# A change to a kernel

A Trainium2 kernel in raw Bass. Each change is traced through the code before it is run; then its result is given, and at the end why.

## The inputs

From the reference program:

~~~python
kernel_name = 'mk_prb_d2_jaxref_r4_e6f30c'
~~~

The reference program's inputs, by name, type and shape:

~~~text
L0_attn_x: float32 [8, 512, 256]
L0_attn_Wq: float32 [256, 1024]
L0_attn_bq: float32 [1024]
L0_attn_Wk: float32 [256, 1024]
L0_attn_bk: float32 [1024]
L0_attn_Wv: float32 [256, 1024]
L0_attn_bv: float32 [1024]
L0_attn_Wo: float32 [1024, 256]
L0_attn_bo: float32 [256]
L0_ffn_weight_int8: int8 [256, 256]
L0_ffn_weight_scale: float32 [256, 1]
L0_ffn_bias: float32 [256]
L1_attn_compare_left: float32 [256, 64]
L1_attn_compare_right: float32 [256, 64]
L1_attn_threshold: float32 [1]
L1_attn_gate_bias: float32 [1]
L1_ffn_W_r: float32 [256, 256]
L1_ffn_W_k: float32 [256, 256]
L1_ffn_W_v: float32 [256, 256]
L1_ffn_mu_r: float32 [256]
L1_ffn_mu_k: float32 [256]
~~~

## The kernel

This version passes the check below. Parts that the changes do not touch are left out, as marked.

~~~python
import concourse.bass as bass
from concourse import mybir
from contextlib import ExitStack
NB = 8
SQ = 512
D = 256
H = 16
L = 64
P = 128
NT = SQ // P
KT = D // P
NP = H // 2
# ... lines 13 to 15 left out
AHEAD = 5
# ... lines 17 to 22 left out
G_Q, G_K, G_V, G_O, G_L, G_R, G_WR, G_WK, G_WV = range(9)
NG = 9
PAIR = {G_Q: slice(1, 3), G_K: slice(0, 4, 3)}
HL = L // 2
C_QK = 0
C_V = C_QK + KT * NP * D
C_O = C_V + KT * H * L
C_LR = C_O + NP * D
C_WR = C_LR + KT * 4 * L
C_WK = C_WR + KT * D
C_WV = C_WK + KT * D
C_END = C_WV + KT * D
V_BV, V_BO, V_FB, V_FS, V_MUR, V_MUK, V_END = 0, 8, 10, 12, 14, 16, 18
def build(nc, x_d, weights_d, w8_d, bqk_d, vec_d, thr_d, gate_d, tab_d, out_d):
# ... lines 37 to 45 left out
    with ctx:
        def sb(name, shape, dt):
            return ctx.enter_context(nc.sbuf_tensor(name, shape, dt))
        def sem(name):
            return ctx.enter_context(nc.semaphore(name))
        x_sb = sb("x_sb", [P, NB * NT, D], f32)
# ... lines 52 to 54 left out
        w8 = sb("w8", [P, KT, D], bf16)
# ... lines 56 to 65 left out
        fbow = sb("fbow", [P, D], f32)
        wsxw = sb("wsxw", [P, D], f32)
# ... lines 68 to 70 left out
        nbx = sb("nbx", [P, NB * NT], f32)
# ... lines 72 to 90 left out
        arena = sb("arena", [P, ARENA], f32)
# ... lines 92 to 101 left out
        WST_AT = OTH_AT + NO * SQ + KT * SQ + KT * SQ // 2 + 2 * D
# ... lines 103 to 126 left out
        fft = carve(2 * D)
        wst_qk = pr_all[:, 0:C_V]
        tabraw = ptf_all[:, 0:2 * SQ].rearrange("p (a s) -> p a s", a=2)
        w8st = ptf_all[:, 2 * SQ:2 * SQ + 2 * KT * D].bitcast(i32)
        wst_v = oth_all[:, 0:C_O - C_V]
        wst_r = carve(C_LR - C_O)
        xn1 = [a[:, C_O - C_V:].rearrange("p (t d) -> p t d", t=NT) for a in (oth_all, otl_all)]
# ... lines 134 to 136 left out
        def columns(b):
# ... lines 138 to 141 left out
            return columns_of(oth_all[:, C_O - C_V:] if b == NB - 1 else xqf_all)
# ... lines 143 to 146 left out
        xn3 = carve(NT * D).rearrange("p (t d) -> p t d", t=NT)
        xn3h = [carve(NT * D, f16).rearrange("p (t d) -> p t d", t=NT) for _ in range(2)]
        xn3l = [carve(NT * D, f16).rearrange("p (t d) -> p t d", t=NT) for _ in range(2)]
# ... lines 150 to 167 left out
        kkh = carve(KT * SQ, f16).rearrange("p (k s) -> p k s", k=KT)
        kkl = carve(KT * SQ, f16).rearrange("p (k s) -> p k s", k=KT)
        y3 = carve(KT * SQ).rearrange("p (w s) -> p w s", w=2)
        carve = carver(WST_AT)
        kr = carve(KT * SQ).rearrange("p (k s) -> p k s", k=KT)
        kk = carve(KT * SQ).rearrange("p (k s) -> p k s", k=KT)
        st3 = sb("st3", [P, NT, 6], f32)
        mv3 = sb("mv3", [P, NB * NT, 2], f32)
        nw3 = sb("nw3", [P, 3, NB * NT], f32)
        nm3 = sb("nm3", [P, 2, NT], f32)
        x_loaded = [sem(f"x_loaded{b}") for b in range(NB)]
        wqk_loaded = sem("wqk_loaded")
        wv_loaded = sem("wv_loaded")
        wo_loaded = sem("wo_loaded")
        wr_loaded = sem("wr_loaded")
        tab_loaded = sem("tab_loaded")
        b_loaded = sem("b_loaded")
        c_loaded = sem("c_loaded")
        vec_loaded = sem("vec_loaded")
        stored = [sem(f"stored{u}") for u in range(2)]
# ... lines 188 to 193 stand in the diff
        xtl_done = sem("xtl_done")
        x_sent = [sem(f"x_sent{u}") for u in range(2)]
        x_in = [sem(f"x_in{u}") for u in range(2)]
        diag_done = sem("diag_done")
        rows_mm = sem("rows_mm")
        amax_done = sem("amax_done")
        wmax_done = sem("wmax_done")
        omax_done = sem("omax_done")
        ones_set = sem("ones_set")
        spread_out = sem("spread_out")
        spread_in = sem("spread_in")
        wt_mm = sem("wt_mm")
        gdiag_done = sem("gdiag_done")
        wall_done = sem("wall_done")
        dset = sem("dset")
        qk_hi = sem("qk_hi")
        qk_lo = sem("qk_lo")
        wv_hi = sem("wv_hi")
        wv_lo = sem("wv_lo")
        wo_hi = sem("wo_hi")
# ... lines 214 to 216 left out
        w8_done = sem("w8_done")
# ... lines 218 to 306 left out
        wv_h = wh[:, C_V:C_O].rearrange("p (k n c) -> p k n c", k=KT, n=NP)
        wv_l = wl[:, C_V:C_O].rearrange("p (k n c) -> p k n c", k=KT, n=NP)
        wo_h = wh[:, C_O:C_LR].rearrange("p (n c) -> p n c", n=NP)
        wo_l = wl[:, C_O:C_LR].rearrange("p (n c) -> p n c", n=NP)
        lr_h = wh[:, C_LR:C_WR].rearrange("p (k a c) -> p k a c", k=KT, a=2)
        lr_l = wl[:, C_LR:C_WR].rearrange("p (k a c) -> p k a c", k=KT, a=2)
        def ffn_w(w, c):
            return w[:, c:c + KT * D].rearrange("p (k c) -> p k c", k=KT)
# ... lines 315 to 319 left out
        def staged(g):
            if g in (G_Q, G_K):
                return wst_qk.rearrange("p (a q c) -> p a q c", q=4, c=L)[:, :, PAIR[g], :]
            if g in (G_L, G_R):
                return wst_r[:, 0:C_WR - C_LR].rearrange("p (k a c) -> p k a c", k=KT, a=2)[:, :, g - G_L:g - G_L + 1, :]
            a = {G_V: wst_v, G_O: wst_r, G_WR: wst_r[:, C_WR - C_LR:C_WK - C_LR],
                 G_WK: wst_r[:, C_WK - C_LR:C_WV - C_LR], G_WV: wst_r[:, C_WV - C_LR:C_END - C_LR]}[g]
# ... lines 327 to 336 left out
        def wgroup(w, g):
            if g in (G_Q, G_K):
                return w[:, C_QK:C_V].rearrange("p (a q c) -> p a q c", q=4, c=L)[:, :, PAIR[g], :]
            if g in (G_L, G_R):
                return w[:, C_LR:C_WR].rearrange("p (k a c) -> p k a c", k=KT, a=2)[:, :, g - G_L:g - G_L + 1, :]
            a, b = {G_V: (C_V, C_O), G_O: (C_O, C_LR), G_WR: (C_WR, C_WK), G_WK: (C_WK, C_WV),
                    G_WV: (C_WV, C_END)}[g]
            return w[:, a:b].unsqueeze(1).unsqueeze(1)
        spread = wl[:, C_LR:C_LR + 2 * 5 * P].bitcast(f32)
        pj, wo, sx, sy, sz, pt0, pt1, ob = banks
        def two_rows(a):
            return a[:].unsqueeze(1).broadcast_to([P, 2, D])
        def o_bank(f):
            return wo if f < AHEAD else pj
        s_tile = {3: sx[:, 0:512], 0: sy[:, 0:128], 2: sy[:, 128:512], 1: sz[:, 0:256]}
        S_BANK = {1: 1, 0: 2, 2: 2, 3: 3}
        def made(per, n, k=0):
            return per * n + k + 1 if n >= 0 else 0
        def absent3(n):
            return not 0 <= n < NB
        @block.sync
        def _(sp):
            def load_rows(b):
                sp.dma_start(x_sb[:, b * NT:(b + 1) * NT, :], x_v[:, b * NT:(b + 1) * NT, :]).then_inc(x_loaded[b], 16)
            load_rows(0)
            sp.dma_start(vec[:], vec_d).then_inc(vec_loaded, 16)
            for k in range(KT):
                half = slice(k * C_V // KT, (k + 1) * C_V // KT)
                sp.dma_start(wst_qk[:, half], weights_d[:, half]).then_inc(wqk_loaded, 16)
            sp.dma_start(tabraw[:], tab_d).then_inc(tab_loaded, 16)
            b4 = bqk_d.rearrange("(q p c e r) -> r q p c e", q=NQ, p=2, c=4, e=2)
            for h in range(4):
                for a, c in ((0, 1 + h % 2), (1, 3 * (h % 2))):
# ... lines 370 to 385 stand in the diff
                sp.wait_ge(xth_done, KT * b + KT)
                sp.dma_start(xscr[b, 0], columns(b)[0]).then_inc(x_sent[b % 2], 16)
                sp.wait_ge(xtl_done, KT * b + KT)
                sp.dma_start(xscr[b, 1], columns(b)[1]).then_inc(x_sent[b % 2], 16)
            def fetch_columns(b):
                u = b % 2
                sp.wait_ge(x_sent[u], 32 * (NB // 2 - 1))
                sp.wait_ge(v_mm, NP * (b - 1))
                sp.wait_ge(xq_step, 3 * (b - 2) + 1)
                for c in range(2):
                    sp.dma_start(xs[u][c][:], xscr[b, c]).then_inc(x_in[u], 16)
            def move_queries(quad, par):
                f = 2 * quad
                after(sp, q_in[par], 64 * (quad // 2))
                for piece, tile, made_by, sent in ((0, hi_e, hie_done, hie_sent), (1, hi_o, hio_done, hio_sent),
                                                   (2, lo_e, loe_done, loe_sent), (3, lo_o, loo_done, loo_sent)):
                    sp.wait_ge(made_by, f + 1)
                    sp.dma_start(scr[par, 0, piece], tile).then_inc(sent, 16)
                after(sp, s_done, 12 * (quad - 1))
                for piece, sent in enumerate((hie_sent, hio_sent, loe_sent, loo_sent)):
                    sp.wait_ge(sent, 16 * (f + 1))
# ... lines 407 to 431 left out
            for quad in range(NB * NQ):
# ... lines 433 to 454 left out
                if quad == 7:
                    sp.wait_ge(wo_lo, 4)
                    sp.dma_start(wst_r, weights_d[:, C_LR:C_END]).then_inc(wr_loaded, 16)
            for b in range(NB):
                for u in range(2):
                    rows = slice(b * NT + 2 * u, b * NT + 2 * u + 2)
                    after(sp, o3_done, made(2, b, u))
                    sp.dma_start(out_v[:, rows, :], x_sb[:, rows, :]).then_inc(stored[u], 16)
# ... lines 463 to 465 left out
        def _(pool):
# ... lines 467 to 470 left out
            for m in (ident, identb):
                pool.affine_select(out=m[:], in_=m[:], compare_op=ALU.not_equal, fill=1.0, base=0,
                                   pattern=[[-1, P]], channel_multiplier=1).then_inc(consts, 1)
            pool.affine_select(out=maskb[:], in_=maskb[:], compare_op=ALU.is_ge, fill=MASKED, base=0,
# ... lines 475 to 479 left out
            for g, by, dsts in ((G_Q, L ** -0.5, (cosq, sinq)), (G_K, 1.0, (cosk, sink))):
# ... lines 481 to 514 left out
            def add_bias(b, h):
                if b == 0 and h == 0:
                    pool.wait_ge(fb_done, 1)
                tiles = x_sb[:, b * NT + 2 * h:b * NT + 2 * h + 2, :]
                pool.tensor_tensor(tiles, tiles, two_rows(fbow), ALU.add).then_inc(fb_done, 1)
            def add_ffn(b, h):
                pool.wait_ge(f_done, 2 * b + h + 1)
                pool.wait_ge(fb_done, 2 * b + h + 2)
                tiles = x_sb[:, b * NT + 2 * h:b * NT + 2 * h + 2, :]
                pool.tensor_tensor(tiles, tiles, fft.rearrange("p (t d) -> p t d", t=2), ALU.add).then_inc(fx_done, 1)
            def ring(n):
                b, r = n // NP - 1, n % NP
                normalise(n, 1, n % 2)
                rotate(n + AHEAD - 1)
                low_e(n + AHEAD - 1)
                low_o(n + AHEAD - 1)
# ... lines 531 to 535 left out
                elif b >= 0 and r % 4 == 1 and n > NP + 1:
                    add_ffn(b, r // 4)
            for n in range(-AHEAD, NR):
# ... lines 539 to 558 left out
            def add_gated(n, w):
# ... lines 560 to 564 left out
                tiles = x_sb[:, n * NT + 2 * w:n * NT + 2 * w + 2, :]
                pool.tensor_tensor(tiles, tiles, y3[:, w].rearrange("p (t d) -> p t d", t=2), ALU.add).then_inc(yx_done, 1)
# ... lines 567 to 582 left out
                mix_before(n + 2, 1)
                add_gated(n, 1)
                mix_before(n + 2, 2)
            pool.wait_ge(xf3_zero, 1)
            mix_before(0, 0)
            mix_before(0, 1)
            for h in range(2):
                add_ffn(NB - 1, h)
            mix_before(0, 2)
            for n in range(-1, NB):
                body3(n, n % 2)
        @block.scalar
        def _(act):
            act.wait_ge(consts, 6)
            act.activation(nm3[:, 0, 0:1], ident[:, 0:1], ACT.Exp)
            def columns_high(b, k):
                act.wait_ge(xt1_done, KT * b + k + 1)
                if 3 <= b < NB - 1:
                    act.wait_ge(x_sent[(b - 1) % 2], 32 * ((b - 1) // 2))
                if b == NB - 1:
                    act.wait_ge(amax_done, b)
# ... lines 604 to 621 stand in the diff
            for g in (G_Q, G_K):
# ... lines 623 to 632 stand in the diff
                    act.wait_ge(setup_done, 3)
                    for c in (2 * n - 12, 2 * n - 11):
                        part = slice(c * SQ, (c + 1) * SQ)
                        act.activation(wh[:, C_O:C_LR][:, part], wst_r[:, part], ACT.Copy, scale=inv[:, G_O:G_O + 1]).then_inc(wo_hi, 1)
                elif 24 <= n < 24 + NG - G_L:
                    act.wait_ge(setup_done, 4)
                    weights_high(G_L + n - 24, wr_hi)
            def high_e(f):
                if no_phase(f):
                    return
                act.wait_ge(r0_done, f + 1)
                after(act, hie_sent, 16 * f)
                act.activation(hi_e, r_e, ACT.Copy).then_inc(hie_done, 1)
            def high_o(f):
                if no_phase(f):
                    return
                act.wait_ge(r1_done, f + 1)
                after(act, hio_sent, 16 * f)
                act.activation(hi_o, r_o, ACT.Copy).then_inc(hio_done, 1)
            def v_whole(n):
                if absent(n):
                    return
                act.wait_ge(v_mm, n + 1)
                act.activation(vf.rearrange("p t c -> p (t c)"), pj[:], ACT.Copy).then_inc(vf_done, 1)
            def exps(n, h, par, tiles):
# ... lines 658 to 660 left out
                for i in tiles:
                    act.wait_ge(max_done, 4 * (2 * n + h) + {1: 1, 0: 3, 2: 3, 3: 4}[i])
                    act.activation(pr[slot][:, OFF[i]:OFF[i + 1]], s_tile[i], ACT.Exp, bias=nm[:, slot, i:i + 1],
                                   accum_out=sm[:, slot, i:i + 1]).then_inc(exp_done, 1)
            def pt_whole(n, j, h=0):
# ... lines 666 to 668 left out
                act.activation(ptf[h][:, TOFF[j]:TOFF[j + 1]], (pt0, pt1)[h][:, 0:P * (NT - j)], ACT.Copy).then_inc(ptf_done[h], 1)
            def out_high(n):
# ... lines 671 to 676 left out
                act.activation(oth[:, n % NO], ob[:], ACT.Identity, bias=bvs[:, n % NP:n % NP + 1]).then_inc(oth_done, 1)
            def ring(n):
# ... lines 679 to 683 left out
                high_e(n + AHEAD - 1)
# ... lines 685 to 687 left out
                high_o(n + AHEAD - 1)
                pt_whole(n, 1)
                exps(n + 1, 0, e, (3,))
                if 0 <= n < NB - 1:
                    normal_rows(n + 1, (0,))
# ... lines 693 to 696 left out
                if 0 <= n < NB - 1:
                    normal_rows(n + 1, (1,))
# ... lines 699 to 702 left out
                if 0 <= n < NB - 1:
                    normal_rows(n + 1, (2, 3))
            for n in range(-AHEAD, NR + 1):
                ring(n)
            def rows_high(n, par):
# ... lines 708 to 711 left out
                act.activation(xn3h[par], xn3, ACT.Copy).then_inc(xn3h_done, 1)
            def xt_high(n, k):
# ... lines 714 to 717 left out
                act.activation(xt3h[:, k, :], banks[2 + k][:], ACT.Copy).then_inc(xt3h_done, 1)
            def xt_whole(n, k):
# ... lines 720 to 722 left out
                act.activation(xf3[:, k, 1:SQ + 1], banks[2 + k][:], ACT.Copy).then_inc(xf3_done, 1)
            def side_high(n, s):
# ... lines 725 to 728 left out
                act.activation((ls3, rh3)[s], banks[2 + s][:], ACT.Copy).then_inc(lrh_done, 1)
            def exp3(n, i, par):
# ... lines 731 to 734 left out
                act.activation(pr3[:, par, i, :], banks[2 + i % 2][:], ACT.Exp, bias=nb3[:, par, i:i + 1], scale=sc_c[:, 0:1],
                               accum_out=sm3[:, par, i:i + 1]).then_inc(exp3_done, 1)
            def pt3_high(n, j):
# ... lines 738 to 741 left out
                act.activation(pt3h[:, j, :], banks[j % 2][:], ACT.Copy).then_inc(pt3h_done, 1)
            def mix_high(n, a):
# ... lines 744 to 747 left out
                act.activation(mixh[:, a, :], mix[:, a, :], ACT.Copy).then_inc(mixh_done, 1)
            def receptance_tanh(n, k, par):
# ... lines 750 to 753 left out
                act.activation(rg[par][:, k, :], banks[6 + k][:], ACT.Tanh, scale=sc_hr[:, 0:1]).then_inc(er_done, 1)
            def key_relu(n, k):
# ... lines 756 to 758 left out
                act.activation(kr[:, k, :], banks[6 + k][:], ACT.Relu, scale=sc[:, G_WK:G_WK + 1]).then_inc(kr_done, 1)
            def key_square(n, k):
# ... lines 761 to 764 left out
                act.activation(kk[:, k, :], kr[:, k, :], ACT.Square).then_inc(kk_done, 1)
            def key_high(n, k):
# ... lines 767 to 770 left out
                act.activation(kkh[:, k, :], kk[:, k, :], ACT.Copy).then_inc(kkh_done, 1)
# ... lines 772 to 802 left out
        def _(dve):
# ... lines 804 to 809 left out
            def root_guess(s, base, var, y0, t1):
                dve.tensor_scalar(t1, var, EPS, None, ALU.add).then_inc(s, 1)
                dve.wait_ge(s, base + 1)
                dve.tensor_scalar(y0.bitcast(u32), t1.bitcast(u32), 1, None, ALU.logical_shift_right).then_inc(s, 1)
                dve.wait_ge(s, base + 2)
                dve.tensor_scalar(y0.bitcast(i32), y0.bitcast(i32), -1.0, float(0x5F3759DF), ALU.mult, ALU.add).then_inc(s, 1)
                dve.wait_ge(s, base + 3)
            def root_step(s, base, r, y0, t1, t2):
                dve.tensor_tensor(t2, y0, y0, ALU.mult).then_inc(s, 1)
                dve.wait_ge(s, base + 4 + 3 * r)
                dve.scalar_tensor_tensor(out=t2, in0=t2, scalar=-0.5, in1=t1, op0=ALU.mult, op1=ALU.mult).then_inc(s, 1)
                dve.wait_ge(s, base + 5 + 3 * r)
                dve.scalar_tensor_tensor(out=y0, in0=t2, scalar=1.5, in1=y0, op0=ALU.add, op1=ALU.mult).then_inc(s, 1)
                dve.wait_ge(s, base + 6 + 3 * r)
            STAT_STEPS = 2 * NT
            ROOT_STEPS = 3 + 3 * NEWTON
            def statistics(tile, turn):
                base = STAT_STEPS * turn
                for c in range(NT):
                    dve.bn_stats(st3[:, c, :], x_sb[:, tile + c, :]).then_inc(st3_step, 1)
                for c in range(NT):
                    dve.wait_ge(st3_step, base + c + 1)
                    dve.sem_inc(dve_passed, 1)
                    dve.bn_aggr(mv3[:, tile + c, :], st3[:, c, :]).then_inc(st3_step, 1)
                dve.wait_ge(st3_step, base + STAT_STEPS)
            def roots(tiles, turn, parts=range(NEWTON + 1)):
                y0, t1, t2 = nw3[:, 0, tiles], nw3[:, 1, tiles], nw3[:, 2, tiles]
                for part in parts:
                    if part == 0:
                        root_guess(d1, turn * ROOT_STEPS, mv3[:, tiles, 1], y0, t1)
                    else:
                        root_step(d1, turn * ROOT_STEPS, part - 1, y0, t1, t2)
            def normal_rows(b, out, done, count):
                for c in range(NT):
                    last = dve.tensor_scalar(out[:, c, :], x_sb[:, b * NT + c, :],
                                             mv3[:, b * NT + c, 0:1], nw3[:, 0, b * NT + c:b * NT + c + 1],
                                             ALU.subtract, ALU.mult)
                last.then_inc(done, count)
            def row_sums(b):
                dve.wait_ge(x_loaded[b], 16)
                statistics(b * NT, b)
            def inverse_roots(batches, turn):
                tiles = slice(batches.start * NT, batches.stop * NT)
                roots(tiles, turn)
                dve.scalar_tensor_tensor(out=nbx[:, tiles], in0=mv3[:, tiles, 0], scalar=-1.0, in1=nw3[:, 0, tiles],
                                         op0=ALU.mult, op1=ALU.mult).then_inc(roots_done, 1)
            def row_maximum(b):
                dve.wait_ge(xn1_done, NT * (b + 1))
                dve.tensor_reduce(amax[:, b:b + 1], xn1[b % 2], AX.XY, ALU.max, apply_absolute_value=True).then_inc(amax_done, 1)
# ... lines 859 to 865 left out
            def over_partitions(count, turn):
                dve.wait_ge(wt_mm, turn + 1)
                link(dset, dve.tensor_reduce(gmax[0:count], ob[0:count, 0:P], AX.X, ALU.max))
                dve.tensor_scalar(gdiag[0:count, 0:count], ident[0:count, 0:count], gmax[0:count, 0:1], None,
                                  ALU.mult).then_inc(gdiag_done, 1)
# ... lines 871 to 886 left out
            def weights_low(g, hi, done):
                dve.wait_ge(*hi)
                dve.scalar_tensor_tensor(out=wgroup(wl, g), in0=staged(g), scalar=inv[:, g:g + 1], in1=wgroup(wh, g),
                                         op0=ALU.mult, op1=ALU.subtract).then_inc(done, 1)
            def pairs_low(g, e):
                for i, (src, (high, low)) in enumerate(halves(g)):
                    if i // 2 == e:
                        dve.wait_ge(qk_hi, 4 * (g - G_Q) + i + 1)
                        for head in range(2):
                            last = dve.scalar_tensor_tensor(out=low[:, :, head], in0=src[:, :, head], scalar=inv[:, g:g + 1],
                                                            in1=high[:, :, head], op0=ALU.mult, op1=ALU.subtract)
                last.then_inc(qk_lo, 1)
            def bias_rows():
                dve.wait_ge(consts, 6)
                dve.wait_ge(vec_loaded, 16)
                link(dset, dve.tensor_tensor(fbo[:], vec[:, V_BO:V_BO + KT], vec[:, V_FB:V_FB + KT], ALU.add))
                for k in range(KT):
                    dve.tensor_scalar(diag[:, k], ident[:], fbo[:, k:k + 1], None, ALU.mult)
                    last = dve.tensor_scalar(diag[:, KT + k], ident[:], vec[:, V_FS + k:V_FS + k + 1], None, ALU.mult)
                last.then_inc(diag_done, 1)
            dve.memset(ones[:], 1.0).then_inc(ones_set, 1)
# ... lines 908 to 915 stand in the diff
                columns_low(0, k)
            over_partitions(2, 0)
            weight_scale(slice(G_Q, G_V), 0)
            dve.wait_ge(b_loaded, 16 * 16)
            for g in (G_Q, G_K):
                dve.tensor_scalar(bcol[:, :, g - G_Q], bcol[:, :, g - G_Q], inv[:, g:g + 1], None, ALU.mult)
            pairs_low(G_Q, 0)
            pairs_low(G_Q, 1)
            def normalised(n):
                if absent3(n):
                    return
                after(dve, tr3_mm, made(2, n - 1, 1))
                after(dve, xn3l_done, made(1, n - 1))
                normal_rows(n, xn3, xn3_done, 1)
            def early(n):
                if n == NR - 2:
# ... lines 932 to 956 stand in the diff
                dve.scalar_tensor_tensor(out=wl[:, C_O:C_LR][:, part], in0=wst_r[:, part], scalar=inv[:, G_O:G_O + 1],
                                         in1=wh[:, C_O:C_LR][:, part], op0=ALU.mult, op1=ALU.subtract).then_inc(wo_lo, 1)
            def part_maximum(c):
                dve.wait_ge(wo_loaded, 16)
                dve.tensor_reduce(omax[:, c:c + 1], wst_r[:, c * SQ:(c + 1) * SQ], AX.X, ALU.max,
                                  apply_absolute_value=True).then_inc(omax_done, 1)
            def first_gap(n):
                if 0 <= n < NB:
                    row_maximum(n)
                if n == NB - 1:
                    dve.wait_ge(amax_done, NB)
                    dve.tensor_reduce(xmax1[:], amax[:], AX.X, ALU.max).then_inc(xm_done, 1)
                elif n == 8:
                    low_part(0)
                elif n == 9:
                    quantise(0, 1)
                elif n == 10:
                    low_part(2)
                elif n == 20:
                    column_maximum(slice(G_L, NG), 4)
# ... lines 977 to 983 stand in the diff
                    part_maximum(n + 1)
                elif n == 5:
                    column_maximum(slice(G_O, G_L), 2)
                    weight_scale(slice(G_O, G_L), 2)
                    dve.tensor_tensor(sc_vo[:], sc[:, G_V:G_V + 1], sc[:, G_O:G_O + 1], ALU.mult)
                elif n == 8:
                    low_part(1)
                elif n == 9:
                    quantise(0, 2)
                elif n == 10:
                    low_part(3)
                elif 13 <= n < 17:
                    if n == 13:
                        dve.wait_ge(wr_loaded, 16)
                        weight_maximum(slice(G_L, G_WR))
                    else:
                        weight_maximum(slice(G_WR + n - 14, G_WR + n - 13))
                elif n == 20:
                    weight_scale(slice(G_L, NG), 4)
                elif n == 21:
                    dve.scalar_tensor_tensor(out=sc_c[:], in0=sc[:, G_L:G_L + 1], scalar=D ** -0.5, in1=sc[:, G_R:G_R + 1],
                                             op0=ALU.mult, op1=ALU.mult)
                    dve.tensor_scalar(sc_hr[:], sc[:, G_WR:G_WR + 1], 0.5, None, ALU.mult)
                elif n == 22:
                    link(dset, dve.tensor_tensor(thr_c[:], inv[:, G_L:G_L + 1], inv[:, G_R:G_R + 1], ALU.mult))
                    dve.scalar_tensor_tensor(out=thr_c[:], in0=thr_c[:], scalar=D ** 0.5, in1=thr[:], op0=ALU.mult, op1=ALU.mult)
                elif n == 23:
                    dve.tensor_scalar(sc_hv[:], sc[:, G_WV:G_WV + 1], 0.5, None, ALU.mult)
                    dve.tensor_scalar(omu[:], vec[:, V_MUR:V_MUR + 4], -1.0, 1.0, ALU.mult, ALU.add)
# ... lines 1013 to 1019 stand in the diff
                elif n == 9:
                    quantise(0, 3)
            def input_scale():
                dve.wait_ge(spread_in, 16 * 2)
                link(dset, dve.tensor_reduce(xscale[:], spread[:, 0:P], AX.X, ALU.max))
                link(dset, dve.tensor_scalar(xscale[:], xscale[:], 1.0 / 127.0, EPS, ALU.mult, ALU.max))
                link(dset, dve.reciprocal(rscale[:], xscale[:]))
                dve.wait_ge(fb_done, 1)
                link(dset, dve.tensor_scalar(wsxw[:], wsxw[:], xscale[:, 0:1], None, ALU.mult))
            def even_terms(f):
                if no_phase(f):
                    return
                odd, quad = f % 2, f // 2 % NQ
                bias, (c, z) = bcol[:, quad, odd, 0:1], ((cosq, sinq), (cosk, sink))[odd]
                dve.wait_ge(e_mm, f + 1)
                if f < 2:
                    dve.wait_ge(tab_done, f + 1)
                after(dve, r0_done, f)
                dve.scalar_tensor_tensor(out=t_ec, in0=pj[:], scalar=bias, in1=c[:], op0=ALU.add, op1=ALU.mult)
                after(dve, r1_done, f)
                dve.scalar_tensor_tensor(out=t_es, in0=pj[:], scalar=bias, in1=z[:], op0=ALU.add, op1=ALU.mult).then_inc(te_done, 1)
            def odd_terms(f):
# ... lines 1042 to 1044 left out
                bias, (c, z) = bcol[:, quad, odd, 1:2], ((cosq, sinq), (cosk, sink))[odd]
                dve.wait_ge(o_mm, f + 1)
                src = o_bank(f)[:]
                dve.scalar_tensor_tensor(out=t_os, in0=src, scalar=bias, in1=z[:], op0=ALU.add, op1=ALU.mult)
                dve.scalar_tensor_tensor(out=t_oc, in0=src, scalar=bias, in1=c[:], op0=ALU.add, op1=ALU.mult).then_inc(to_done, 1)
            def maxima(n, h, par, tiles):
# ... lines 1051 to 1053 left out
                for i in tiles:
# ... lines 1055 to 1073 left out
            def quantise(b, step):
# ... lines 1075 to 1080 left out
                elif step == 1:
                    dve.wait_ge(xq_step, 3 * b + 1)
                    dve.tensor_scalar(xqf, xqf, rscale[:, 0:1], 127.0, ALU.mult, ALU.min).then_inc(xq_step, 1)
                elif step == 2:
                    dve.wait_ge(xq_step, 3 * b + 2)
                    dve.tensor_scalar(xqf, xqf, -128.0, MAGIC, ALU.max, ALU.add).then_inc(xq_step, 1)
                else:
                    dve.wait_ge(xq_step, 3 * b + 3)
                    if b == 0:
                        dve.wait_ge(x_sent[0], 32 * (NB // 2 - 1))
                    dve.tensor_scalar(xq, xqf, MAGIC, None, ALU.subtract).then_inc(xq_done, 1)
            def ffn_part(b, h, bank):
                dve.wait_ge(f_mm, 2 * b + h + 1)
                after(dve, fx_done, 2 * b + h)
                dve.tensor_tensor(fft.rearrange("p (t d) -> p t d", t=2), bank[:].rearrange("p (t d) -> p t d", t=2), two_rows(wsxw),
                                  ALU.mult).then_inc(f_done, 1)
            def residual(b, h, bank):
                dve.wait_ge(wo_mm, 16 * b + 8 * h + 8)
                dve.wait_ge(fx_done, 2 * b + h + 1)
                tiles = x_sb[:, b * NT + 2 * h:b * NT + 2 * h + 2, :]
                dve.scalar_tensor_tensor(out=tiles, in0=bank[:].rearrange("p (t d) -> p t d", t=2), scalar=sc_vo[:, 0:1], in1=tiles,
# ... lines 1102 to 1108 stand in the diff
                maxima(n + 1, 0, e, (1,))
                out_low(n - 1)
                first_gap(n)
                maxima(n + 1, 0, e, (0, 2))
                pt_whole(n, 0)
                if n == NP + 2 or tail and r % 4 == 0 and n > NP:
                    ffn_part(b - 1, r // 4, wo)
                maxima(n + 1, 0, e, (3,))
                if 1 <= n < NB:
                    columns_low(n, 0)
                pt_whole(n, 1)
                second_gap(n)
                even_terms(n + AHEAD)
                inverse(n + 1, 0, e)
                maxima(n + 1, 1, e, (1,))
                pt_whole(n, 2)
                maxima(n + 1, 1, e, (0, 2))
                if 1 <= n < NB:
                    columns_low(n, 1)
                maxima(n + 1, 1, e, (3,))
                pt_whole(n, 3)
                odd_terms(n + AHEAD)
# ... lines 1131 to 1139 left out
            for n in range(-AHEAD, NR):
# ... lines 1141 to 1155 left out
            def top(n, p, par):
# ... lines 1157 to 1161 left out
                two = slice(2 * p, 2 * p + 2)
# ... lines 1163 to 1194 left out
            def final(n, w, par):
# ... lines 1196 to 1199 left out
                for t in range(2):
                    i = 2 * w + t
                    tile = x_sb[:, n * NT + i, :]
                    last = dve.scalar_tensor_tensor(out=tile, in0=banks[4 + w][:, t * D:(t + 1) * D], scalar=rc3[:, par, i:i + 1],
# ... lines 1204 to 1248 left out
            roots(slice((NB - 2) * NT, NB * NT), 3)
# ... lines 1250 to 1252 left out
        def _(pe):
            pe.wait_ge(consts, 6)
            def columns_of_rows(b, k):
                pe.wait_ge(xn1_done, NT * (b + 1))
                after(pe, xtl_done, KT * (b - 1) + KT + k if b else 0)
                dst = banks[2 + k] if b == 0 else wo
                for c in range(NT):
                    last = pe.transpose(dst[:, c * P:(c + 1) * P], xn1[b % 2][:, c, k * P:(k + 1) * P], ident[:])
# ... lines 1261 to 1263 left out
            def weight_maxima(groups, turn):
                pe.wait_ge(wmax_done, groups.stop)
                maxima_across(wmax, groups, turn)
            def maxima_down(groups, turn):
                count = groups.stop - groups.start
                pe.wait_ge(gdiag_done, turn + 1)
                pe.matmul(ob[:, P:P + count], ones[0:count, :], gdiag[0:count, 0:count], start=True, stop=True).then_inc(wall_done, 1)
            def fill(count):
                for _ in range(count):
                    pe.matmul(sx[:, 0:P], identb[:], maskb[:], start=True, stop=True)
# ... lines 1274 to 1281 left out
            weight_maxima(slice(G_Q, G_V), 0)
            maxima_down(slice(G_Q, G_V), 0)
            fill(36)
# ... lines 1285 to 1304 left out
            def evens(f):
                if no_phase(f):
                    return
                after(pe, te_done if f < AHEAD else to_done, f)
                after(pe, vf_done, f - AHEAD + 1)
                quad_block(f, 0)
            def odds(f):
                if no_phase(f):
                    return
                if f < AHEAD:
# ... lines 1315 to 1318 left out
            def v(n):
# ... lines 1320 to 1323 left out
                if no_phase(n + AHEAD - 1):
                    after(pe, vf_done, n)
                else:
                    pe.wait_ge(to_done, n + AHEAD)
                if n == 0:
                    pe.wait_ge(wv_lo, 1)
# ... lines 1330 to 1336 left out
            def scores(n, h, tiles):
# ... lines 1338 to 1341 left out
                if h == 0 and tiles[0] == 1 and hh == 0:
                    pe.wait_ge(q_in[par], 64 * (n // 4 + 1))
                    pe.wait_ge(k_in[par], 96 * (n // 4 + 1))
                after(pe, exp_done, 4 * g - 4 + {1: 1, 0: 3, 3: 4}[tiles[0]])
                for i in tiles:
# ... lines 1347 to 1374 left out
            def attended(b, h, pairs, bank):
                for p in pairs:
                    if b == 0 and h == 0:
                        pe.wait_ge(wo_lo, p // 2 + 1)
                    slot = (NP * b + p) % NO
                    pe.wait_ge(otl_done, NP * b + p + 1)
                    if p == 0:
                        pe.wait_ge(f_done, 2 * b + h + 1)
                    for t in range(2):
                        rows = slice((2 * h + t) * P, (2 * h + t + 1) * P)
                        for a, (o, w) in enumerate(((oth, wo_h), (oth, wo_l), (otl, wo_h))):
                            last = pe.matmul(bank[:, t * D:(t + 1) * D], o[:, slot, rows], w[:, p, :],
                                             start=(p == 0 and a == 0 and t == 0), stop=(p == NP - 1 and a == 2 and t == 1),
                                             skip_group_check=True)
                    last.then_inc(wo_mm, 1)
            def ffn(b, h, bank):
                pe.wait_ge(xq_done, b + 1)
                after(pe, x1_done, 2 * b + (h if bank is wo else 0))
                if b == 0 and h == 0:
                    pe.wait_ge(w8_done, 1)
                    pe.wait_ge(xtl_done, KT * NB)
                for t in range(2):
# ... lines 1397 to 1402 stand in the diff
                v(n)
                pt(n, 0, 0, o)
                scores(n + 1, 0, (0, 2))
                if n == NP + 2:
                    ffn(0, 0, wo)
                elif n == NP + 3:
                    attended(0, 0, (3, 4), wo)
                elif n > NP + 1:
                    if r % 4 == 0:
                        ffn(b, r // 4, wo)
                    else:
                        attended(b, r // 4, (2 * (r % 4),), wo)
                if 1 <= n < NB:
                    columns_of_rows(n, 0)
                pt(n, 0, 1, o)
# ... lines 1418 to 1431 stand in the diff
                elif n == NP + 3:
                    attended(0, 0, (5, 6, 7), wo)
                elif n > NP + 1:
                    attended(b, r // 4, (0, 1) if r % 4 == 0 else (2 * (r % 4) + 1,), wo)
                if 1 <= n < NB:
                    columns_of_rows(n, 1)
                pt(n, 2, 0, o)
                pt(n, 2, 1, o)
                scores(n + 1, 1, (0, 2))
                pt(n, 3, 0, o)
# ... lines 1442 to 1447 stand in the diff
            def ffn3(w_at, hi, lo, c):
                wh_, wl_ = ffn_w(wh, w_at), ffn_w(wl, w_at)
                cols = slice(c * P, (c + 1) * P)
                return [q for k in range(KT) for q in ((wh_[:, k, cols], hi(k)), (wh_[:, k, cols], lo(k)),
                                                       (wl_[:, k, cols], hi(k)))]
            def bank_free(users):
                for s, per, n, k in users:
                    if not absent3(n):
                        after(pe, s, made(per, n, k))
                        return
            def turn(n, k, *users):
                if absent3(n):
                    return
                after(pe, xn3_done, made(1, n))
                bank_free(users)
                for c in range(NT):
                    last = pe.transpose(banks[2 + k][:, c * P:(c + 1) * P], xn3[:, c, k * P:(k + 1) * P], ident[:])
                last.then_inc(tr3_mm, 1)
            def sides(n, s, *users):
                if absent3(n):
                    return
# ... lines 1469 to 1482 left out
            def rows_product(bank, w, parts, inc):
                for t in range(2):
                    rows = slice((2 * w + t) * P, (2 * w + t + 1) * P)
                    for a, (lhs, rhs) in enumerate(parts):
                        last = pe.matmul(bank[:, t * D:(t + 1) * D], lhs[:, rows], rhs, start=(t == 0 and a == 0),
# ... lines 1488 to 1520 left out
            def av3(n, j, par):
# ... lines 1522 to 1527 left out
                for a, (pp, vv) in enumerate(((pt3h, xn3h[par]), (pt3h, xn3l[par]), (pt3l, xn3h[par]))):
                    for t in range(NT):
                        last = pe.matmul(banks[4 + t // 2][:, t % 2 * D:(t % 2 + 1) * D], pp[:, j, t * P:(t + 1) * P], vv[:, j],
# ... lines 1531 to 1582 left out
def kernel(**inputs):
# ... lines 1584 to 1601 left out
    arrays = {
        "x": a["L0_attn_x"].reshape(NB * SQ, D), "weights": weights, "w8": w8, "bqk": bqk, "vec": vec,
# ... lines 1604 to 1608 left out
    out = nc.dram_tensor("out", (NB * SQ, D), mybir.dt.float32, kind="ExternalOutput").ap()
    build(nc, *args, out)
    r = run_bass_kernel_spmd(nc, [{"in_" + k: v for k, v in arrays.items()}], core_ids=[0])
    return r.results[0]["out"].reshape(NB, SQ, D)
~~~

## The check

Each version is built for the chip and then run in the instruction-level simulator with its race detector on. The run must end, and the outputs must be finite and agree with the reference within bounds. A version can fail by a data race, a semaphore race, a deadlock, NaN or inf, wrong values, a read of memory that it has not written, or a refusal by the build. The simulator fills memory that was never written with NaN and refuses most reads of bytes that still belong to an earlier tile. The race detector takes semaphore waits and drains, with what follows from them, as order. Queue order serves between TensorE's matmuls and transposes, except in the row-tile case below; on another engine it does not order a compute instruction's write after an earlier compute instruction's read, whatever the distance. It also counts as data races, when nothing orders them, two engines on one PSUM bank and 32-partition quadrant, reads included; two matmuls from different row tiles of one tiling mode into one bank and quadrant; and two Pool instructions in which different Q7 cores both read or both write the same 16 partitions, the cores being counted from each operand's start partition. A wait on an engine's compute instruction covers its earlier compute instructions. Most reads of SBUF or PSUM bytes last written under another tensor's name are refused, padding included.

## Change 1, to the kernel above

~~~diff
--- before.py
+++ after.py
@@ -188,6 +188,8 @@
         consts = sem("consts")
         d1 = sem("d1")
         roots_done = sem("roots_done")
+        act_step = sem("act_step")
+        act_stats = sem("act_stats")
         xn1_done = sem("xn1_done")
         xt1_done = sem("xt1_done")
         xth_done = sem("xth_done")
@@ -370,16 +372,15 @@
                     for e in range(2):
                         sp.dma_start(bcol[h * HL:(h + 1) * HL, :, a, e], b4[:, :, h // 2, c, e],
                                      allow_slow_non_contiguous=True).then_inc(b_loaded, 16)
+            load_rows(3)
+            load_rows(4)
             sp.dma_start(wst_v, weights_d[:, C_V:C_O]).then_inc(wv_loaded, 16)
-            load_rows(1)
-            load_rows(2)
+            for b in (1, 5, 2, 6, 7):
+                load_rows(b)
             sp.dma_start(w8st, w8_d.bitcast(i32)).then_inc(c_loaded, 16)
-            load_rows(3)
-            sp.dma_start(wst_r, weights_d[:, C_O:C_LR]).then_inc(wo_loaded, 16)
             sp.dma_start(thr[:], thr_d.partition_broadcast(P)).then_inc(c_loaded, 16)
             sp.dma_start(gate[:], gate_d.partition_broadcast(P)).then_inc(c_loaded, 16)
-            for b in range(4, NB):
-                load_rows(b)
+            sp.dma_start(wst_r, weights_d[:, C_O:C_LR]).then_inc(wo_loaded, 16)
             def store_columns(b):
                 if not 2 <= b < NB:
                     return
@@ -604,18 +605,34 @@
                 src = banks[2 + k] if b == 0 else wo
                 act.activation(columns(b)[0][:, k], src[:], ACT.Copy).then_inc(xth_done, 1)
             def normal_rows(b, tiles):
-                act.wait_ge(roots_done, 2)
+                act.wait_ge(roots_done, 2 if b > 0 else 1)
                 after(act, amax_done, b - 1)
                 after(act, xt1_done, KT * (b - 1))
                 for c in tiles:
                     t = b * NT + c
                     act.activation(xn1[b % 2][:, c, :], x_sb[:, t, :], ACT.Identity, bias=nbx[:, t:t + 1],
                                    scale=nw3[:, 0, t:t + 1]).then_inc(xn1_done, 1)
+            def row_sums(b):
+                tiles, base = range(b * NT, b * NT + NT), (2 * NT + 2) * (b - 3)
+                all_tiles = slice(b * NT, b * NT + NT)
+                act.wait_ge(x_loaded[b], 16)
+                for t in tiles:
+                    act.activation(xn1[1][:, t % NT, :], x_sb[:, t, :], ACT.Identity, accum_out=nw3[:, 1, t:t + 1]).then_inc(act_step, 1)
+                act.wait_ge(act_step, base + NT)
+                act.activation(nbx[:, all_tiles], nw3[:, 1, all_tiles], ACT.Copy, scale=-1.0 / D).then_inc(act_step, 1)
+                act.wait_ge(act_step, base + NT + 1)
+                for t in tiles:
+                    act.activation(xn1[1][:, t % NT, :], x_sb[:, t, :], ACT.Square, bias=nbx[:, t:t + 1],
+                                   accum_out=nw3[:, 2, t:t + 1]).then_inc(act_step, 1)
+                act.wait_ge(act_step, base + 2 * NT + 1)
+                act.activation(mv3[:, all_tiles, 0], nw3[:, 1, all_tiles], ACT.Copy, scale=1.0 / D).then_inc(act_step, 1)
+                act.activation(mv3[:, all_tiles, 1], nw3[:, 2, all_tiles], ACT.Copy, scale=1.0 / D).then_inc(act_stats, 1)
             def weights_high(g, done):
                 act.activation(wgroup(wh, g), staged(g), ACT.Copy, scale=inv[:, g:g + 1]).then_inc(done, 1)
             act.wait_ge(rows_mm, 1)
             act.activation(fbow[:], ob[:, 0:D], ACT.Copy)
             act.activation(wsxw[:], ob[:, D:2 * D], ACT.Copy).then_inc(fb_done, 1)
+            normal_rows(0, range(NT))
             for k in range(KT):
                 columns_high(0, k)
             act.wait_ge(setup_done, 1)
@@ -623,10 +640,15 @@
                 for src, (high, low) in halves(g):
                     act.activation(high, src, ACT.Copy, scale=inv[:, g:g + 1]).then_inc(qk_hi, 1)
             def later_weights(n):
-                if n == 1 - AHEAD:
+                if n == -AHEAD:
+                    row_sums(3)
+                    row_sums(4)
+                elif -AHEAD < n < 3 - AHEAD:
+                    row_sums(n + AHEAD + 4)
+                elif n == 3 - AHEAD:
+                    row_sums(7)
                     act.wait_ge(c_loaded, 16 * 3)
                     act.activation(w8[:], w8st.rearrange("p (k c w) -> p k c w", k=KT, w=2)[:, :, :, 0], ACT.Copy).then_inc(w8_done, 1)
-                elif n == 3 - AHEAD:
                     act.wait_ge(setup_done, 2)
                     weights_high(G_V, wv_hi)
                 elif n in (6, 7):
@@ -908,8 +930,6 @@
             bias_rows()
             row_sums(0)
             inverse_roots(slice(0, 1), 0)
-            dve.wait_ge(roots_done, 1)
-            normal_rows(0, xn1[0], xn1_done, NT)
             dve.wait_ge(wqk_loaded, 32)
             weight_maximum(slice(G_Q, G_V))
             for k in range(KT):
@@ -932,25 +952,18 @@
                     dve.wait_ge(r1_done, NPH)
                     normalised(0)
                 elif n == -AHEAD:
+                    pairs_low(G_K, 0)
+                    pairs_low(G_K, 1)
+                elif n == 1 - AHEAD:
                     dve.wait_ge(wv_loaded, 16)
                     weight_maximum(slice(G_V, G_O))
                     row_sums(1)
-                    pairs_low(G_K, 0)
-                    pairs_low(G_K, 1)
-                elif n == 1 - AHEAD:
+                elif n == 2 - AHEAD:
+                    over_partitions(1, 1)
                     row_sums(2)
-                    row_sums(3)
-                    over_partitions(1, 1)
-                elif n == 2 - AHEAD:
-                    row_sums(4)
-                    row_sums(5)
+                elif n == 3 - AHEAD:
                     weight_scale(slice(G_V, G_O), 1)
                     dve.tensor_scalar(bvs[:], vec[:, V_BV:V_BV + NP], inv[:, G_V:G_V + 1], None, ALU.mult)
-                elif n == 3 - AHEAD:
-                    row_sums(6)
-                    row_sums(7)
-                    weights_low(G_V, (wv_hi, 1), wv_lo)
-                    inverse_roots(slice(1, NB), 1)
             def low_part(c):
                 part = slice(c * SQ, (c + 1) * SQ)
                 dve.wait_ge(wo_hi, c + 1)
@@ -977,7 +990,9 @@
                 elif 25 <= n < 25 + NG - G_L:
                     weights_low(G_L + n - 25, (wr_hi, n - 24), wr_lo)
             def second_gap(n):
-                if n == 0:
+                if n == -1:
+                    weights_low(G_V, (wv_hi, 1), wv_lo)
+                elif n == 0:
                     part_maximum(0)
                     part_maximum(1)
                 elif n == 1 or n == 2:
@@ -1013,7 +1028,10 @@
                 elif NR - 6 <= n <= NR - 3:
                     roots(slice(0, (NB - 2) * NT), 2, (n - (NR - 6),))
             def ring_end(n):
-                if n == 7:
+                if n == -1:
+                    dve.wait_ge(act_stats, NB - 3)
+                    inverse_roots(slice(1, NB), 1)
+                elif n == 7:
                     quantise(0, 0)
                 elif n == 8:
                     input_scale()
@@ -1102,7 +1120,7 @@
                                          op0=ALU.mult, op1=ALU.add).then_inc(x1_done, 1)
             def row_statistics(b):
                 dve.wait_ge(x1_done, 2 * b + 2)
-                statistics(b * NT, b + NB)
+                statistics(b * NT, b + 3)
             def ring(n):
                 b, r, e = n // NP, n % NP, (n + 1) % 2
                 tail = b >= 1
@@ -1397,6 +1415,7 @@
                     rows = slice((2 * h + t) * P, (2 * h + t + 1) * P)
                     product(bank[:, t * D:(t + 1) * D], [(xq[:, k, rows], w8[:, k, :]) for k in range(KT)],
                             f_mm if t == 1 else None)
+            FILL = (0, 60, 0, 50)
             def ring(n):
                 b, r, o, e = n // NP - 1, n % NP, n % 2, (n + 1) % 2
                 scores(n + 1, 0, (1,))
@@ -1418,14 +1437,9 @@
                 scores(n + 1, 0, (3,))
                 pt(n, 1, 0, o)
                 pt(n, 1, 1, o)
-                if n == 1 - AHEAD:
-                    fill(120)
+                if -AHEAD < n < -1:
+                    fill(FILL[n + AHEAD])
                 evens(n + AHEAD)
-                if n == 1 - AHEAD:
-                    weight_maxima(slice(G_V, G_O), 1)
-                if n == 2 - AHEAD:
-                    fill(60)
-                    maxima_down(slice(G_V, G_O), 1)
                 scores(n + 1, 1, (1,))
                 if n == NP + 2:
                     attended(0, 0, (0, 1, 2), wo)
@@ -1442,6 +1456,11 @@
                 scores(n + 1, 1, (3,))
                 pt(n, 3, 1, o)
                 odds(n + AHEAD)
+                if n == 2 - AHEAD:
+                    weight_maxima(slice(G_V, G_O), 1)
+                elif n == 3 - AHEAD:
+                    maxima_down(slice(G_V, G_O), 1)
+                    fill(30)
                 av(n)
             for n in range(-AHEAD, NR):
                 ring(n)
~~~

### Trace

1. Hunks in order.
   - Semaphores `act_step` and `act_stats` are added.
   - SP load order: batches 3 and 4 come before `wst_v`, then 1, 5, 2, 6, 7, then `w8st`, `thr`, `gate`, and `wst_r` last.
   - ACT: `normal_rows` waits `roots_done` 1 for batch 0. A new `row_sums` writes `xn1[1]`, `nw3` planes 1 and 2, `nbx` and `mv3`. `normal_rows(0, range(NT))` is added.
   - ACT `later_weights`: row sums of batches 3 to 7 at n = -5..-2; the `w8` copy moves from n=-4 to n=-2.
   - DVE prologue: `normal_rows(0)` and its `roots_done` wait are removed.
   - DVE `early`: work is re-spread, with statistics for batches 1 and 2 only.
   - DVE `second_gap(-1)` takes `weights_low(G_V)`; `ring_end(-1)` takes the wait on `act_stats` and `inverse_roots(1..NB)`.
   - `row_statistics` uses turn b + 3.
   - PE: a `FILL` table (bank `sx`); the G_V maxima (bank `ob`) move to the ends of rings -3 and -2.

2. Loads. All are issued without waits. Each batch keeps its own `x_loaded[b]`. `c_loaded` still gets three increments of 16, and its consumer waits for the full 48. Destinations do not change, so reordering adds no overlap.

3. Does `act_step` count correctly? Per batch: 4 (Identity) + 1 (nbx) + 4 (Square) + 1 (mv3 mean) = 10 = `2 * NT + 2`.
   - Batch 3: base 0, waits 4, 5, 9.
   - Batch 5: base 20, waits 24, 25, 29.
   - Batch 7: base 40, waits 44, 45, 49.
   - Each value needs exactly the preceding increments, all from ACT. The last instruction of a batch increments `act_stats`, reaching 5 = `NB - 3` after batch 7. No other increment can meet these waits.

4. Read-after-write on ACT. `nw3[:,1]` accumulators are read after wait base+4, `nbx` after base+5, `nw3[:,2]` after base+9. The two scratch passes over `xn1[1]` are separated by base+4. The next batch's Identity writes follow the wait at base+9, which covers the Squares. `normal_rows(1)` writes `xn1[1]` after `roots_done` 2, which follows `act_stats` 5. Closed by `dve.wait_ge(act_stats, NB - 3)`.

5. Values: `nbx` = -sum/256, and the Square sums (x-mean)², scaled by 1/D into variance; the mean goes to `mv3[...,0]`. The reader `root_guess` adds EPS itself. These match the mean and variance that `bn_aggr` supplies for the other batches. Operands are fp32 SBUF, with a bias and accumulator per partition, forms that `exps` and `normal_rows` use. The Trainium skill says that the accumulator output adds fp32 results along the free dimension.

6. `nw3` and `nbx` across engines. DVE's turn-1 roots write planes 0..2 of tiles 4:32 and `nbx` there. ACT reads tiles 12:32 of planes 1 and 2 before `act_stats`, so DVE's writes come after. Turn 0 used tiles 0:4 only, disjoint from ACT's tiles 12 and up.

7. Batch 0 rows. DVE's last write, `nbx`, increments `roots_done` to 1, and its neighbouring waits on `d1` place `nw3[:,0,0:4]` before it. ACT waits 1, then adds four increments to `xn1_done`, meeting `NT * (b + 1)` = 4 on PE and DVE. `after` gets -1 and -2; the same helper is called with `12 * (quad - 1)` = -12 at quad 0, so a non-positive count is meant to pass. Now every `xn1_done` increment comes from ACT. Does the removed DVE wait leave anything exposed? Next is `weight_maximum` on `wst_qk`, guarded by `wqk_loaded`; it needs no rows.

8. Could ACT block at `rows_mm` while PE waits for `xn1_done`? That needs PE to transpose batch 0 before the row matmuls. `rows_mm` depends on `diag_done`, which `bias_rows` sets before `row_sums(0)`. The PE prologue lines are left out, so a cycle cannot be shown there.

9. `statistics` turns. DVE now runs turns 0, 1, 2, then `row_statistics(0)` at 3 up to `row_statistics(7)` at 10. The base is 8 × turn and each call gives 8 increments, so turn 3 starts at 24 after three calls. Consistent. Root turns remain 0, 1, 2, 3.

10. Is there a cycle in the G_V chain?
    - DVE `early(-4)` sets the G_V maximum.
    - PE at the end of ring -3 (after `odds(2)`) waits `wmax_done` 3 and gives `wt_mm` 2.
    - DVE `early(-3)` runs `over_partitions(1, 1)`, giving `gdiag_done` 2.
    - PE at the end of ring -2 runs `maxima_down`, giving `wall_done` 2.
    - DVE `early(-2)` runs `weight_scale`; ACT `later_weights(-2)` waits `setup_done` 2 and gives `wv_hi`; DVE `second_gap(-1)` gives `wv_lo`; PE `v(0)` in ring 0 waits for it.

    Even if `early` opens DVE's ring, PE's `evens(2)` needs `te_done` 2, made by DVE ring -4. The `odds` waits are partly left out. On the same scheme `odds(2)` would want ring -4's terms. The same shift holds at ring -2, so the printed part has no cycle.

11. Can ACT's later wait at ring -2 stall DVE? Phase 3 needs Pool's rotation of phase 2, whose visible ACT predecessors are high parts of phase 1, done in ACT ring -3. Apart from its own `act_step` increments, ACT `row_sums` waits only on loads. At -1, `inverse_roots` waits on ACT work of ring -2; ACT's `normal_rows(1)` waits `roots_done` 2 in ring 0. Forward only.

12. Banks. `ob`: DVE's `gmax` read precedes `gdiag_done`, which PE awaits before writing column P. The scale read precedes `wv_lo`, which PE awaits in `v(0)` before `av(0)`. `FILL` gives 60, 0, 50 at n = -4, -3, -2, plus 30 at the end of -2, all in `sx`. Scores of pair 0 reach `sx` in ring -1, later on PE, and their DVE and ACT readers follow. TensorE writes land in issue order as the Trainium skill's PSUM page states.

13. The delayed `w8` copy reads `w8st` inside `ptf_all`. `ptf` is first rewritten in ring 0, by ACT and perhaps DVE, after PE transposes that depend on `exp_done` from ACT ring -1, later than the copy. Those waits cover the read. The PE consumer still waits `w8_done`.

14. Staged G_V, `oth_all[:, 0:C_O - C_V]`, is now read by DVE at ring -1. `out_high(0)` overwrites `oth` only after `av(0)`, behind `wv_lo`. `xn1[0]` lies beyond that range, so ACT's early rows do not touch it. `x_sb` rows read by `row_sums` are read again by ACT's `normal_rows` before any addition.

15. The riskiest access is the scratch use of `xn1[1]` from ring -5; the printed lines name no other user that early, and the `act_step`, `act_stats` and `roots_done` waits order its reuse. The left-out PE prologue and `ring_end` call stay as residual risk. No fault emerged, so the forecast is that the version passes.

Verdict before the run: it passes the check (chance of passing: 80 in 100).

### Result

The version passed the check. It also gave the right result on a Trainium2 chip.

## Why change 1 passed

A near version failed with a data race:

~~~text
RaceCondition: Single-core race (core 0)
WRITE(arena) without proper synchronization with prior op READ(arena) which is Activation instruction #90, but this WRITE is only synchronized with Activation instructions through #89.
Prior Instruction I-3490 : ACT Activation wait:S[c_loaded]>=48 out=[dt.bfloat16@w8_set:[[512, 128], [1, 512]]] in=[dt.int32@arena_set+16896:[[28672, 128], [2, 512]], 0, 1, 0] func=ActivationFunctionType.Copy  update:S[w8_done]++1
Current Instruction I-6649 : DVE TensorCopy wait:S[pt_done1]>=1 out=[dt.float32@arena_set+17152:[[28672, 128], [1, 512]]] in=[dt.float32@bank6_set:[[512, 128], [1, 512]]]  update:S[ptf_done1]++1
~~~

From that version to this one:

~~~diff
--- before.py
+++ after.py
@@ -646,9 +646,8 @@
                 elif -AHEAD < n < 3 - AHEAD:
                     row_sums(n + AHEAD + 4)
-                elif n == -1:
+                elif n == 3 - AHEAD:
+                    row_sums(7)
                     act.wait_ge(c_loaded, 16 * 3)
                     act.activation(w8[:], w8st.rearrange("p (k c w) -> p k c w", k=KT, w=2)[:, :, :, 0], ACT.Copy).then_inc(w8_done, 1)
-                elif n == 3 - AHEAD:
-                    row_sums(7)
                     act.wait_ge(setup_done, 2)
                     weights_high(G_V, wv_hi)
@@ -1122,5 +1121,5 @@
             def row_statistics(b):
                 dve.wait_ge(x1_done, 2 * b + 2)
-                statistics(b * NT, b + NB)
+                statistics(b * NT, b + 3)
             def ring(n):
                 b, r, e = n // NP, n % NP, (n + 1) % 2
~~~

The place where the near version broke is the reuse of `w8st`, staged in `ptf_all`. `w8st` occupies arena elements 16896 to 17919, and DVE's first copy into `ptf[1]` writes 17152 to 17663.

Here the `w8` copy sits at `n == 3 - AHEAD` (ring -2), before `weights_high(G_V, wv_hi)` on the same ACT queue. DVE calls `weights_low(G_V, (wv_hi, 1), wv_lo)` in ring -1, and its `dve.wait_ge(*hi)` comes before any ring-0 transpose copy. By the check's statement, a wait on an engine's compute instruction covers its earlier compute instructions, so that wait also covers the `w8` read.

The near version put the copy at `elif n == -1:`, after the `wv_hi` increment. The message names the pair: the read is Activation #90 with `update:S[w8_done]++1`, the write is the DVE TensorCopy that waits `pt_done1`, and DVE is ordered only through #89. Neither `wv_hi` nor `act_stats` can cover a copy issued after them, and the `pt_done1` wait did not reach it either. The diff's other line, the turn in `row_statistics`, mends a separate fault that the message does not concern: with only three row sums on DVE, `st3_step` could reach 28 there, while turn 8 waits for 65.

The trace in hindsight. Step 13 decided the case: it found the reuse of `w8st` and placed the copy in ring -2, ahead of the ring -1 exponentials. It closed the pair through `exp_done`; the waits that link it to PE's transposes are left out. The printed link is `wv_hi`: step 10 lists it in the weight chain, but step 13 does not apply it to the copy. Step 15 ranked `xn1[1]` as riskiest, while the near run failed at `w8st`. Steps 8, 10, 11 and 14 also lean partly on left-out lines. The pass settles step 8's and step 10's doubts about a cycle for the simulator; the separate chip run gave the right result.

To carry over. When a compute instruction's read of a staging buffer is moved along an engine's queue, check that it still precedes a compute instruction's increment on which the buffer's next writer waits, or that another wait or a drain covers it. In this kernel the copy must stay ahead of the `wv_hi` increment or be covered by another wait.
